# A change to a kernel

A Trainium2 kernel in raw Bass. Each change is traced through the code before it is run; then its result is given, and at the end why.

## The inputs

From the reference program:

~~~python
kernel_name = 'mk_macaron_d1_jaxref_r8_b701f2'
~~~

The reference program's inputs, by name, type and shape:

~~~text
L0_attn_x: float32 [16, 256, 128]
L0_attn_Wq: float32 [128, 512]
L0_attn_Wkv: float32 [128, 128]
L0_attn_Wo: float32 [512, 128]
L0_attn_norm_w: float32 [128]
L0_attn_norm_b: float32 [128]
L0_attn_out_norm_w: float32 [128]
L0_attn_out_norm_b: float32 [128]
L0_ffn_norm1_w: float32 [128]
L0_ffn_norm2_w: float32 [128]
L0_ffn_Wq: float32 [128, 128]
L0_ffn_Wdkv: float32 [64, 128]
L0_ffn_Wuk: float32 [128, 64]
L0_ffn_Wuv: float32 [128, 64]
L0_ffn_Wo: float32 [128, 128]
L0_ffn_ln_g: float32 [64]
L0_ffn_ln_b: float32 [64]
L0_ffn_gate_w: float32 [4, 128]
L0_ffn_gate_b: float32 [4]
L0_ffn_W1: float32 [4, 512, 128]
L0_ffn_b1: float32 [4, 512]
L0_ffn_W2: float32 [4, 128, 512]
L0_ffn_b2: float32 [4, 128]
~~~

## The kernel

This version passes the check below. Parts that the changes do not touch are left out, as marked.

~~~python
from contextlib import ExitStack
import concourse.bass as bass
import numpy as np
from concourse import mybir
F32 = mybir.dt.float32
F32R = mybir.dt.float32r
BF16 = mybir.dt.bfloat16
ALU = mybir.AluOpType
ACT = mybir.ActivationFunctionType
AX = mybir.AxisListType
P = 128
NB, SEQ, D = 16, 256, 128
NT = NB * SEQ // P
# ... lines 14 to 19 stand in the diff
AH, AD = 8, 64
EPS5, EPS6 = 1e-5, 1e-6
BIG = 1e30
GRP = 4
MSCALE = float(MD) ** -0.5
# ... lines 25 to 27 left out
def due(count):
    return max(count, 0) if is_int(count) else count
def value(eng, count):
    return due(count) if is_int(count) else eng.to_reg(count)
def cols(start, size):
    return slice(start, start + size) if is_int(start) else bass.ds(start, size)
def words(view):
    return view.bitcast(F32)
class Tiles:
    pass
def setup_phase(nc, T, A, sem):
    loaded = {name: sem(f"load_{name}") for name in ("x", "small", "w1", "w2")}
    step = sem("setup_step")
    zeroed = sem("setup_zeroed")
    tiles = ExitStack()
    def own(name, shape, dt=F32):
# ... lines 44 to 47 left out
    rows = own("rows", [GR, 2 + 2 * NE])
# ... lines 49 to 51 left out
    small = [
        (T.norm1, A["norm1"]), (T.wdkv, A["wdkv"]), (T.wq, A["wq"]), (T.wq_swap, A["wq_swap"]),
        (T.ln_g, A["ln_g"]), (T.ln_b, A["ln_b"]), (T.wuk, A["wuk"]), (T.wuk_swap, A["wuk_swap"]),
        (T.wuv, A["wuv"]), (T.wo, A["wo"]), (T.cos, A["cos"]), (T.sin, A["sin"]),
        (T.norm2, A["norm2"]), (T.gate, A["gate"]), (T.gate_b, A["gate_b"].to_broadcast([P, NE])),
        (rows, A["gate_sel"]),
        (T.awq, A["awq"]), (T.awk, A["awk"]), (T.awv, A["awv"]), (T.awo, A["awo"]),
# ... lines 59 to 64 stand in the diff
        def _(sp):
            sp.dma_start(T.X[:, :].rearrange("p (t d) -> p t d", d=D),
                         A["x"].rearrange("b (k p) d -> p (b k) d", p=P)).then_inc(loaded["x"], 16)
            sp.dma_start(w1[:, :], A["w1"]).then_inc(loaded["w1"], 16)
            sp.dma_start(w2[:, :], A["w2"]).then_inc(loaded["w2"], 16)
            sp.wait_ge(loaded["x"], 16)
# ... lines 71 to 78 left out
        def _(pool):
# ... lines 80 to 82 left out
            pool.memset(T.neg[:, :, :], 0.0).then_inc(zeroed, 1)
            pool.wait_ge(zeroed, 1)
            for m in (T.ident, T.ident_bf):
                pool.affine_select(out=m[:, :], in_=m[:, :], compare_op=ALU.not_equal, fill=1.0, base=0,
# ... lines 87 to 113 stand in the diff
            dve.tensor_copy(T.b2_rows[:, :], part[:, HID:HID + D])
# ... lines 115 to 130 stand in the diff
        self.bn = sem("mla_bn")
        self.stats = sem("mla_stats")
        self.veps = sem("mla_veps")
        self.rnorm = sem("mla_rnorm")
        self.u = sem("mla_u")
        self.turn = {k: sem(f"mla_{k}_ready") for k, _ in MISC_TURNS}
        self.taken = {k: sem(f"mla_{k}_taken") for k, _ in MISC_TURNS}
# ... lines 138 to 141 left out
        self.latn = sem("mla_latn")
        self.rot = sem("mla_rot")
# ... lines 144 to 150 stand in the diff
        self.mx_done = [sem(f"mla_mx_done{v}") for v in range(MX_BANKS)]
        self.st_full = [sem(f"mla_st_full{s}") for s in range(ST_BANKS)]
        self.exp = [sem(f"mla_exp{s}") for s in range(ST_BANKS)]
# ... lines 154 to 157 left out
def mla_phase(nc, T, S, base):
    tiles = ExitStack()
    with tiles:
        def sb(name, shape, dt=F32):
            return tiles.enter_context(nc.sbuf_tensor(f"mla{base}_{name}", shape, dt))
# ... lines 163 to 175 left out
        latn = sb("latn", [P, KT, LAT])
        latT = sb("latT", [LAT, SEQ])
# ... lines 178 to 185 stand in the diff
        mt_lo = sb("mt_lo", [MH, SEQ], F32R)
        pr = sb("pr", [P, RING, 512])
        ot = sb("ot", [P, 2, GRP, SEQ])
# ... lines 189 to 205 stand in the diff
            here = [(k, i + o) for k, o in MISC_TURNS if ok(i + o)]
            at = [k for k, _ in here].index(kind)
            if at:
                return here[at - 1]
            if is_int(i):
                old = [(k, i - 1 + o) for k, o in MISC_TURNS if ok(i - 1 + o)]
                return old[-1] if old else None
            return MISC_TURNS[-1][0], i + (MISC_TURNS[-1][1] - 1)
        first = 3 if base == 0 else 1
        def run(eng, iteration):
            for i in range(-3, first):
                iteration(i, i % 2)
            pairs = (NB - 3 - first) // 2
            with eng.Fori(0, pairs) as j:
                iteration(j * 2 + first, 1)
                iteration(j * 2 + (first + 1), 0)
            for i in range(2 * pairs + first, NB + 1):
# ... lines 223 to 245 stand in the diff
            def scale_factors(b):
                count0 = value(pool, n(b))
                count1 = value(pool, n(b - 1))
# ... lines 249 to 252 left out
                pool.tensor_scalar(veps[:, 1, :], mv[:, :, 1], 1.0 + EPS6, EPS5 * EPS6,
                                   ALU.mult, ALU.add).then_inc(S.veps, 1)
                pool.wait_ge(S.veps, due(n(b)))
                pool.tensor_tensor(rs[:, :, :], veps[:, :, :], T.neghalf[:, :, 0:KT], ALU.pow).then_inc(S.rnorm, 1)
            def latent_factors(b):
                count0 = value(pool, n(b))
                count1 = value(pool, n(b - 1))
                pool.wait_ge(T.made, 1)
                pool.wait_ge(S.lat_stats, count0)
                pool.wait_ge(S.latn, count1)
# ... lines 263 to 278 stand in the diff
                pool.wait_ge(T.made, 1)
                pool.wait_ge(S.exp[s % ST_BANKS], count0)
# ... lines 281 to 284 left out
                ins = pool.affine_select(out=view, in_=view, compare_op=ALU.is_ge, fill=0.0, base=0,
                                         pattern=[[0, view.shape[1]], [1, P]], channel_multiplier=-1)
                if s % 3 == 2:
                    ins.then_inc(S.masked[s // 3], 1)
            def iteration(i, par):
# ... lines 290 to 302 stand in the diff
        def _(act):
            def copy_out(kind, b, dst, src, func=ACT.Copy, **kw):
                act.wait_ge(S.turn[kind], due(n(b)))
                act.activation(dst, src, func, **kw).then_inc(S.taken[kind], 1)
            def exponentials(b, s):
                act.wait_ge(S.st_full[s % ST_BANKS], due(nu(b, s, ST_BANKS)))
                if s >= RING:
                    act.wait_ge(S.ov_full[(s - RING) // 3], due(n(b)))
# ... lines 311 to 322 stand in the diff
                        act.wait_ge(S.turn["q"], due(n(i + 1)))
                        copy_out("un_t", i + 2, unT[:, :], misc[:, 0:SEQ], scale=T.norm1[:, 0:1])
                    if s == 2 and ok(i - 1):
                        take_products(i - 1, 3, 1 - par)
                    if s == 4 and ok(i + 2):
                        act.wait_ge(S.turn["v"], due(n(i + 1)))
                        copy_out("latent_t", i + 2, latT[:, :], misc[0:LAT, 0:SEQ], ACT.Identity,
# ... lines 330 to 351 stand in the diff
        @block.vector
        def _(dve):
            def row_stats(b):
                for k in range(KT):
                    ins = dve.bn_stats(st6[:, k, :], X[:, cols(b * SEQ + k * D, D)])
                ins.then_inc(S.bn, 1)
                count0 = value(dve, n(b))
                dve.wait_ge(T.made, 1)
                dve.wait_ge(S.bn, count0)
                for k in range(KT):
                    ins = dve.bn_aggr(mv[:, k, :], st6[:, k, :])
                ins.then_inc(S.stats, 1)
            def norm_rows(b):
                dve.wait_ge(S.rnorm, due(n(b)))
                dve.wait_ge(S.turn["un_t"], due(n(b - 1)))
                for k in range(KT):
                    at = cols(b * SEQ + k * D, D)
                    dve.tensor_scalar(U[:, at], X[:, at], mv[:, k, 0:1], rs[:, 0, k:k + 1],
                                      ALU.subtract, ALU.mult)
                    ins = dve.tensor_scalar(un[:, k, :], X[:, at], mv[:, k, 0:1], rs[:, 1, k:k + 1],
                                            ALU.subtract, ALU.mult)
                ins.then_inc(S.u, 1)
            def latent_stats(b):
                dve.wait_ge(S.turn["latent"], due(n(b)))
                dve.tensor_copy(lat[:, :, :], misc[:, 0:KT * LAT].rearrange("p (k c) -> p k c", k=KT))\
                    .then_inc(S.taken["latent"], 1)
                dve.wait_ge(S.taken["latent"], due(n(b)))
# ... lines 379 to 387 left out
            def norm_latents(b):
                dve.wait_ge(S.lat_rnorm, due(n(b)))
                dve.wait_ge(S.turn["latent_t"], due(n(b - 1)))
                for k in range(KT):
                    ins = dve.tensor_scalar(latn[:, k, :], lat[:, k, :], lmv[:, k, 0:1], lrs[:, k:k + 1],
                                            ALU.subtract, ALU.mult)
# ... lines 394 to 400 stand in the diff
            def place_values(b, buf):
                dve.wait_ge(S.taken["v"], due(n(b)))
                dve.wait_ge(S.ov_full[GRP - 1], due(n(b - 2)))
                dve.tensor_copy(va[buf][:, :, :, 0:MD], vst[:, :, :, :]).then_inc(S.va, 1)
            def norm_heads(b, k):
                kind = f"head_t{k}"
                heads = misc[:, :].rearrange("p (h c) -> p h c", c=MW)
                dve.wait_ge(S.turn[kind], due(n(b)))
                dve.reciprocal(rec[:, k, :], heads[:, :, MD]).then_inc(S.recip[k], 1)
                dve.wait_ge(S.recip[k], due(n(b)))
                dve.wait_ge(S.turn["out_t"], due(n(b - 1)))
                dve.tensor_tensor(on[:, k, :, :], heads[:, :, 0:MD],
                                  rec[:, k, :].unsqueeze(2).to_broadcast([P, MH, MD]), ALU.mult)\
                    .then_inc(S.taken[kind], 1)
            def maxima(b, v):
# ... lines 416 to 458 stand in the diff
            def turn(kind, b, buf):
                if kind == "un_t":
                    pe.wait_ge(S.u, due(n(b)))
                    for k in range(KT):
                        ins = pe.transpose(misc[:, k * P:(k + 1) * P], un[:, k, :], T.ident[:, :])
                elif kind == "latent":
                    pe.wait_ge(S.taken["un_t"], due(n(b)))
# ... lines 466 to 475 left out
                elif kind == "k":
                    pe.wait_ge(S.taken["latent_t"], due(n(b)))
# ... lines 478 to 491 left out
                elif kind == "out_t":
                    pe.wait_ge(S.taken["head_t0"], due(n(b)))
                    pe.wait_ge(S.taken["head_t1"], due(n(b)))
# ... lines 495 to 497 left out
                elif kind == "wo":
                    pe.wait_ge(S.taken["out_t"], due(n(b)))
# ... lines 500 to 502 left out
                else:
                    pe.wait_ge(S.mx_done[(SLOTS - 1) % MX_BANKS], due(nu(b, SLOTS - 1, MX_BANKS)))
                    for k in range(KT):
                        ins = pe.transpose(misc[0:MH, k * P:(k + 1) * P], mx[:, k, :], T.ident[:, :])
# ... lines 507 to 513 stand in the diff
                heads = [4 * g + 2 * part, 4 * g + 2 * part + 1] if part < 2 else [4 * g + m for m in range(4)]
                t0 = 0 if part < 2 else P
# ... lines 516 to 537 stand in the diff
            def value_products(b, g, buf):
                if g == 0:
                    pe.wait_ge(S.va, due(n(b)))
# ... lines 541 to 545 left out
                for kt in range(KT):
                    for m in range(GRP):
                        h = 4 * g + m
                        s = 3 * g + (m // 2 if kt == 0 else 2)
                        size = SEQ - kt * P
                        at = (m % 2 if kt == 0 else m) * size
                        ins = pe.matmul(ov[g % 2][MW * m:MW * (m + 1), kt * P:SEQ], va[buf][:, kt, h, :],
                                        pr[:, s % RING, at:at + size], start=(kt == 0), stop=(kt == KT - 1),
                                        skip_group_check=True)
# ... lines 555 to 562 stand in the diff
                            free = value(pe, n(prev[1])) if prev else None
                            if kind == "latent_t":
                                pe.wait_ge(T.made, 1)
                            if prev:
                                pe.wait_ge(S.taken[prev[0]], free)
# ... lines 568 to 577 stand in the diff
                        if ok(i + off):
                            value_products(i + off, g, (par + off) % 2)
            run(pe, iteration)
CT = 4
CN = CT * P
NC = NT // CT
# ... lines 584 to 587 left out
GR = 3 * NE
class MoeSems:
    def __init__(self, sem):
# ... lines 591 to 598 left out
        self.xt = sem("moe_xt")
# ... lines 600 to 615 left out
def moe_phase(nc, T, S, base, out=None):
    tiles = ExitStack()
    with tiles:
        def sb(name, shape, dt=F32):
            return tiles.enter_context(nc.sbuf_tensor(f"moe{base}_{name}", shape, dt))
# ... lines 621 to 645 left out
        X, U = T.X, T.U
        def ok(c):
            return not is_int(c) or 0 <= c < NC
        def n(c):
            return c + (base + 1)
        def m(c, q):
            return (c + base) * (NQ // HR) + (q // HR + 1)
        def run(eng, iteration):
            first = 3 if base == 0 else 1
# ... lines 655 to 663 left out
        def _(sp):
            if out is None:
                return
            rows = out.rearrange("(c b) (k p) d -> c p (b k) d", p=P, b=NB // NC)
            for c in range(NC):
                sp.wait_ge(S.x, n(c))
                sp.dma_start(rows[c], X[:, c * CN:(c + 1) * CN].rearrange("p (t d) -> p t d", d=D))\
                    .then_inc(S.stored, 16)
            sp.wait_ge(S.stored, 16 * NC)
# ... lines 673 to 717 left out
        def _(dve):
# ... lines 719 to 740 left out
            def choose(c):
                def step(k):
# ... lines 743 to 752 left out
                dve.wait_ge(S.pick, step(3))
                dve.tensor_copy(seen[:, :, 1], eq[:, :, 0]).then_inc(S.pick, 1)
                for e in (1, 2):
                    dve.wait_ge(S.pick, step(3 + e))
                    dve.tensor_tensor(seen[:, :, e + 1], seen[:, :, e], eq[:, :, e], ALU.max)\
                        .then_inc(S.pick, 1)
                dve.wait_ge(S.pick, step(6))
# ... lines 760 to 763 left out
            def finish(c):
                dve.wait_ge(S.yt_ready, due(n(c)))
                at = cols(c * CN, CN)
                dve.tensor_tensor(total[:, :], yt[:, :], U[:, at], ALU.add).then_inc(S.sum, 1)
# ... lines 768 to 791 left out
        def _(pe):
# ... lines 793 to 816 left out
            def iteration(i, par):
                for q in range(NQ):
# ... lines 819 to 838 left out
                    if q == 8 and ok(i + 1):
                        c = i + 1
                        pe.wait_ge(S.xt, due(n(c)))
# ... lines 842 to 853 left out
PR4 = 4
PAIRS = AH // 2
# ... lines 856 to 863 stand in the diff
        self.stats = sem("mqa_stats")
        self.sum_eps = sem("mqa_sum_eps")
# ... lines 866 to 868 left out
        self.turn = {k: sem(f"mqa_{k}_ready") for k, _ in MISC_ORDER}
        self.taken = {k: sem(f"mqa_{k}_taken") for k, _ in MISC_ORDER}
# ... lines 871 to 876 left out
        self.mx = [sem(f"mqa_mx{n}") for n in range(2)]
# ... lines 878 to 892 left out
def mqa_phase(nc, T, S):
    tiles = ExitStack()
    with tiles:
        def sb(name, shape, dt=F32):
            return tiles.enter_context(nc.sbuf_tensor(f"mqa_{name}", shape, dt))
# ... lines 898 to 927 left out
        qp = [pb(f"q{n}") for n in range(2)]
        misc = pb("misc")
        block = tiles.enter_context(nc.Block("mqa"))
        X = T.X
        def ok(b):
            return not is_int(b) or 0 <= b < NB
        def n(b):
            return b + 1
        def nh(b, h):
# ... lines 937 to 941 left out
        def before(i, kind):
            here = [(k, i + o) for k, o in MISC_ORDER if ok(i + o)]
            at = [k for k, _ in here].index(kind)
# ... lines 945 to 950 left out
        def run(eng, iteration):
            first = 3
# ... lines 953 to 960 left out
        def take(eng, copy, b, h):
            eng.wait_ge(S.pt_full[h % 2], due(nh(b, h)))
            if h >= PR4:
                eng.wait_ge(S.ov_full[(h - PR4) // 2 % 2], due(np_(b, (h - PR4) // 2)))
            else:
                eng.wait_ge(S.ov_full[(h + AH - PR4) // 2 % 2], due(np_(b - 1, (h + AH - PR4) // 2)))
            copy(pt[:, h % PR4, :, :].rearrange("p t q -> p (t q)"), ptp[:, :]).then_inc(S.pt_sb[h % 2], 1)
        @block.gpsimd
        def _(pool):
# ... lines 970 to 988 left out
            def finish(b):
                pool.wait_ge(S.o_norm, due(n(b)))
                row = lambda t: t[:, :].unsqueeze(1).to_broadcast([P, KT, D])
# ... lines 992 to 995 left out
                at = cols(b * SEQ, SEQ)
# ... lines 997 to 1016 left out
        def _(act):
# ... lines 1018 to 1040 left out
            def iteration(i, par):
                for s in range(AH):
# ... lines 1043 to 1069 left out
                    if s in PAIR_SLOTS:
                        off, p = PAIR_SLOTS[s]
# ... lines 1072 to 1075 left out
        def _(dve):
            def row_stats(b):
                for k in range(KT):
                    ins = dve.bn_stats(st6[:, k, :], X[:, cols(b * SEQ + k * D, D)])
                ins.then_inc(S.bn, 1)
                count0 = value(dve, n(b))
                dve.wait_ge(T.made, 1)
                dve.wait_ge(S.bn, count0)
                for k in range(KT):
                    ins = dve.bn_aggr(mv[:, k, :], st6[:, k, :])
                ins.then_inc(S.stats, 1)
            def norm_rows(b):
                dve.wait_ge(S.rnorm, due(n(b)))
                dve.wait_ge(S.turn["xt"], due(n(b - 1)))
                for k in range(KT):
                    ins = dve.tensor_scalar(xn[:, k, :], X[:, cols(b * SEQ + k * D, D)], mv[:, k, 0:1],
                                            rs[:, k:k + 1], ALU.subtract, ALU.mult)
                ins.then_inc(S.xn, 1)
# ... lines 1094 to 1108 left out
            def out_rows(b):
                dve.wait_ge(S.turn["wo"], due(n(b)))
                dve.tensor_copy(o_sb[:, :, :].rearrange("p k d -> p (k d)"), misc[:, 0:KT * D])\
                    .then_inc(S.taken["wo"], 1)
                dve.wait_ge(S.taken["wo"], due(n(b)))
# ... lines 1114 to 1129 left out
            def iteration(i, par):
                for s in range(AH):
                    if ok(i):
                        maximum(i, s)
                    if s == 3 and ok(i + 1):
# ... lines 1135 to 1137 left out
                        dve.scalar_tensor_tensor(k_lo[buf][:, :], misc[:, 0:SEQ], ASCALE,
                                                 k_hi[buf][:, :].bitcast(F32), op0=ALU.mult, op1=ALU.subtract)\
                            .then_inc(S.taken["kv"], 1)
# ... lines 1141 to 1160 left out
        def _(pe):
            def scores(b, h, buf):
                s = h % 2
                pe.wait_ge(S.q, due(nq(b, h // 2)))
                if h == 0:
                    pe.wait_ge(S.taken["kv"], due(n(b)))
                pe.wait_ge(S.exp[s], due(nh(b, h) - 1))
                for t in range(KT):
# ... lines 1169 to 1171 left out
                    ins = pe.matmul(out, q, k_hi[buf][:, :], start=False, stop=(t == KT - 1),
                                    skip_group_check=True)
                ins.then_inc(S.s_full[s], 1)
            def transposes(b, h):
                s = h % 2
                pe.wait_ge(S.pn[s], due(nh(b, h)))
                pe.wait_ge(S.pt_sb[1 - s], due(nh(b, h - 1) if h else nh(b - 1, AH - 1)))
                for kt in range(KT):
                    for t in range(KT):
                        at = kt * SEQ + t * P
# ... lines 1182 to 1184 left out
            def value_products(b, p, buf):
                for s in range(2):
                    pe.wait_ge(S.pt_sb[s], due(nh(b, 2 * p + s)))
                pe.wait_ge(S.ov_sb[p % 2], due(np_(b, p) - 1))
                for kt in range(KT):
                    for m in range(2):
                        ins = pe.matmul(ovp[p % 2][AD * m:AD * (m + 1), 0:SEQ], vals[buf][:, kt, :],
                                        pt[:, (2 * p + m) % PR4, kt, :], start=(kt == 0), stop=(kt == KT - 1),
                                        skip_group_check=True)
                ins.then_inc(S.ov_full[p % 2], 1)
            def turn(kind, b):
# ... lines 1196 to 1204 left out
                else:
                    for r in range(2):
                        pe.wait_ge(S.ov_sb[r], due(np_(b, PAIRS - 2 + r)))
                    for k in range(KT):
                        for p in range(PAIRS):
                            ins = pe.matmul(misc[:, k * D:(k + 1) * D], oT[:, p, k * P:(k + 1) * P],
                                            T.awo[:, p * D:(p + 1) * D], start=(p == 0), stop=(p == PAIRS - 1))
                return ins
            def iteration(i, par):
# ... lines 1214 to 1221 stand in the diff
                                pe.wait_ge(S.taken[prev[0]], due(n(prev[1])))
                            turn(kind, i + off).then_inc(S.turn[kind], 1)
                    if s in Q_SLOTS and ok(i + 1):
                        b, p = i + 1, Q_SLOTS[s]
                        pe.wait_ge(S.taken["xt"], due(n(b)))
# ... lines 1227 to 1237 left out
                    if s in PAIR_SLOTS:
                        off, p = PAIR_SLOTS[s]
# ... lines 1240 to 1242 left out
def rotary_tables():
    half = MD // 2
    inv_freq = (np.float32(1.0) / np.float32(10000.0) ** (np.arange(half, dtype=np.float32) / np.float32(half)))
    angle = np.arange(SEQ, dtype=np.float32)[:, None] * inv_freq[None, :].astype(np.float32)
# ... lines 1247 to 1259 stand in the diff
        for e in range(NE):
            row = out[part * NE + e]
            row[0] = -1.0 if part > 0 else 0.0
            row[1] = -1.0 if part > 1 else 0.0
# ... lines 1264 to 1291 left out
def build(nc, A, out):
    ctx = ExitStack()
    with ctx:
        def sb(name, shape, dt=F32):
            return ctx.enter_context(nc.sbuf_tensor(name, shape, dt))
        def sem(name):
            return ctx.enter_context(nc.semaphore(name))
        T = Tiles()
        T.made = sem("made")
        T.X = sb("X", [P, NT * D])
        T.U = sb("U", [P, NT * D])
        T.wq, T.wq_swap = sb("wq", [D, P]), sb("wq_swap", [D, P])
        T.wuk, T.wuk_swap = sb("wuk", [LAT, P]), sb("wuk_swap", [LAT, P])
# ... lines 1305 to 1312 stand in the diff
        T.w2_hi, T.w2_lo = sb("w2_hi", [P, NQ * D], F32R), sb("w2_lo", [P, NQ * D], F32R)
        T.gate_rows, T.b2_rows = sb("gate_rows", [GR, NQ * P], BF16), sb("b2_rows", [GR, D], BF16)
        T.awq, T.awk, T.awv = sb("awq", [D, AH * P]), sb("awk", [D, P]), sb("awv", [D, AD])
        T.awo = sb("awo", [P, PAIRS * D])
        T.norm_w, T.norm_b = sb("norm_w", [D, 1]), sb("norm_b", [D, 1])
        T.out_w, T.out_b = sb("out_w", [P, D]), sb("out_b", [P, D])
        T.neghalf = sb("neghalf", [P, 2, KT])
        T.ident, T.ident_bf = sb("ident", [P, P]), sb("ident_bf", [P, P], BF16)
        T.neg = sb("neg", [P, 4, P], BF16)
# ... lines 1322 to 1339 left out
~~~

## The check

Each version is built for the chip and then run in the instruction-level simulator with its race detector on. The run must end, and the outputs must be finite and agree with the reference within bounds. A version can fail by a data race, a semaphore race, a deadlock, NaN or inf, wrong values, a read of memory that it has not written, or a refusal by the build. The simulator fills memory that was never written with NaN and refuses most reads of bytes that still belong to an earlier tile.

## Change 1, to the kernel above

~~~diff
--- before.py
+++ after.py
@@ -14,6 +14,7 @@
 KT = SEQ // P
 MH, MD = 16, 8
 MW = 32
+HH = MH // 2
 LAT = 64
 NE, HID = 4, 512
 HC = HID // P
@@ -59,6 +60,9 @@
         (T.norm_w, A["norm_w"]), (T.norm_b, A["norm_b"]),
         (T.out_w, A["out_w"].to_broadcast([P, D])), (T.out_b, A["out_b"].to_broadcast([P, D])),
     ]
+    def ones_under_keys(eng, buf):
+        rows = T.stack[buf][4 * MD:4 * MD + 2, :].bitcast(F32).rearrange("p (h c) -> p h c", h=MH)
+        eng.memset(rows[:, :, SEQ:2 * SEQ], 1.0)
     small_count = 16 * (len(small) + 6)
     with tiles, nc.Block("setup") as block:
         @block.sync
@@ -87,27 +91,27 @@
                                    pattern=[[-1, P]], channel_multiplier=1)
             pool.affine_select(out=T.neg[:, :, :], in_=T.neg[:, :, :], compare_op=ALU.is_ge, fill=-BIG, base=0,
                                pattern=[[0, 4], [-1, P]], channel_multiplier=1).then_inc(T.made, 1)
-            for buf in range(2):
-                pool.memset(T.kstack[buf][:, :].bitcast(F32), 0.0).then_inc(zeroed, 1)
-            pool.wait_ge(zeroed, 3)
-            for buf in range(2):
-                pool.memset(T.kstack[buf][4 * MD:4 * MD + 2, :].bitcast(F32), 1.0)
+            pool.memset(T.stack[1][:, :].bitcast(F32), 0.0).then_inc(zeroed, 1)
+            pool.wait_ge(zeroed, 2)
+            ones_under_keys(pool, 1)
         @block.vector
         def _(dve):
+            dve.memset(T.stack[0][:, :].bitcast(F32), 0.0).then_inc(step, 1)
+            dve.wait_ge(step, 1)
+            ones_under_keys(dve, 0)
             for buf in range(2):
-                dve.memset(T.qstack[buf][:, :].bitcast(F32), 0.0)
                 dve.memset(T.va[buf][:, :, :, :], 1.0)
             dve.wait_ge(loaded["small"], small_count)
             dve.tensor_copy(near[:, :], bias[:, :]).then_inc(step, 1)
-            dve.wait_ge(step, 1)
+            dve.wait_ge(step, 2)
             dve.scalar_tensor_tensor(rest[:, :], near[:, :], rows[:, 0:1], bias[:, :], op0=ALU.mult, op1=ALU.add)\
                 .then_inc(step, 1)
-            dve.wait_ge(step, 2)
+            dve.wait_ge(step, 3)
             dve.tensor_copy(near[:, :], rest[:, :]).then_inc(step, 1)
-            dve.wait_ge(step, 3)
+            dve.wait_ge(step, 4)
             dve.scalar_tensor_tensor(part[:, :], near[:, :], rows[:, 1:2], rest[:, :], op0=ALU.mult, op1=ALU.add)\
                 .then_inc(step, 1)
-            dve.wait_ge(step, 4)
+            dve.wait_ge(step, 5)
             for e in range(NE):
                 dve.tensor_scalar(T.gate_rows[:, e * HID:(e + 1) * HID], part[:, 0:HID],
                                   rows[:, 2 + e:3 + e], rows[:, 2 + NE + e:3 + NE + e], ALU.mult, ALU.add)
@@ -115,16 +119,19 @@
             for k, (name, w, hi, lo) in enumerate((("w1", w1, T.w1_hi, T.w1_lo), ("w2", w2, T.w2_hi, T.w2_lo))):
                 dve.wait_ge(loaded[name], 16)
                 dve.tensor_copy(hi[:, :], w[:, :]).then_inc(step, 1)
-                dve.wait_ge(step, 5 + k)
+                dve.wait_ge(step, 6 + k)
                 dve.tensor_tensor(lo[:, :], w[:, :], hi[:, :].bitcast(F32), ALU.subtract)
-MISC_TURNS = [("un_t", 2), ("latent", 2), ("q", 2), ("head_t0", -1), ("latent_t", 2), ("k", 2), ("v", 2),
-              ("head_t1", -1), ("out_t", -1), ("wo", -1), ("max_t", 1)]
-MAX_UNITS = {3: (0, 1), 4: (2, 3), 5: (4, 5), 6: (6, 7), 7: (8, 9), 8: (10, 11)}
+LATENT_MISC = {0: ("un_t", 2), 1: ("latent", 2), 2: ("q", 2), 3: ("head_t0", -1), 4: ("latent_t", 2), 5: ("k", 2),
+              6: ("head_t1", -1), 7: ("out_t", -1), 8: ("max_t", 1), 9: ("v", 2), 11: ("wo", -1)}
+MISC_TURNS = [LATENT_MISC[s] for s in sorted(LATENT_MISC)]
+UNITS = [unit for half in range(2) for unit in
+         [(half * HH + 4 * m, 4, 0) for m in range(2)] + [(half * HH + 2 * m, 2, 1) for m in range(4)]]
+MAX_SLOTS = {0: (0, 1), 1: (2,), 2: (3, 4), 3: (5,), 4: (6, 7), 5: (8, 9), 6: (10,), 7: (11,)}
 VALUE_SLOTS = {1: (-1, 3), 4: (0, 0), 7: (0, 1), 10: (0, 2)}
 SLOTS = 12
 MX_BANKS, ST_BANKS = 2, 3
 RING = 6
-STACK_DMAS = 9 * 16
+STACK_DMAS = 5 * 16
 MAXROW_DMAS = 2 * 16
 class MlaSems:
     def __init__(self, sem):
@@ -144,7 +151,7 @@
         self.hi = sem("mla_hi")
         self.lo = sem("mla_lo")
         self.va = sem("mla_va")
-        self.stack = sem("mla_stack")
+        self.stack = [sem(f"mla_stack{n}") for n in range(2)]
         self.maxrow = sem("mla_maxrow")
         self.mt_hi = sem("mla_mt_hi")
         self.mx_full = [sem(f"mla_mx_full{v}") for v in range(MX_BANKS)]
@@ -178,8 +185,8 @@
         t_cos = sb("t_cos", [P, 2, SEQ])
         t_sin = sb("t_sin", [P, 2, SEQ])
         rot = sb("rot", [P, 2, SEQ])
-        hi = sb("hi", [P, 2, SEQ], F32R)
-        lo = sb("lo", [P, 2, SEQ], F32R)
+        parts = sb("parts", [P, 4, SEQ], F32R)
+        hi, lo = parts[:, 0:3:2, :], parts[:, 1:4:2, :]
         vst = sb("vst", [P, KT, MH, MD])
         mx = sb("mx", [P, KT, MH])
         mt_hi = sb("mt_hi", [MH, SEQ], F32R)
@@ -189,17 +196,25 @@
         rec = sb("rec", [P, KT, MH])
         on = sb("on", [P, KT, MH, MD])
         onT = sb("onT", [D, SEQ])
-        qs, ks, va = T.qstack, T.kstack, T.va
+        va = T.va
         st = [pb(f"st{n}") for n in range(3)]
         mxp = [pb(f"mxp{n}") for n in range(2)]
         ov = [pb(f"ov{n}") for n in range(2)]
         misc = pb("misc")
         block = tiles.enter_context(nc.Block(f"mla{base}"))
         X, U = T.X, T.U
+        def queries(buf, h, first=0, size=SEQ):
+            return T.stack[buf][:, h * 2 * SEQ + first:h * 2 * SEQ + first + size]
+        def keys(buf, h, first=0, size=SEQ):
+            return T.stack[buf][:, (h * 2 + 1) * SEQ + first:(h * 2 + 1) * SEQ + first + size]
+        def query_rows(buf, row, rows, h, heads):
+            return words(T.stack[buf][row:row + rows, :].rearrange("p (h c) -> p h c", h=MH)[:, h:h + heads, 0:SEQ])
         def ok(b):
             return not is_int(b) or 0 <= b < NB
         def n(b):
             return b + (base + 1)
+        def nr(b, which):
+            return (b + base) * 2 + (which + 1)
         def nu(b, unit, banks):
             return (b + base) * (SLOTS // banks) + (unit // banks + 1)
         def before(i, kind):
@@ -223,23 +238,23 @@
                 iteration(i, i % 2)
         @block.sync
         def _(sp):
+            def stack(b, half, buf):
+                last = (SLOTS // 2) * (half + 1) - 1
+                sp.wait_ge(S.st_full[last % ST_BANKS], due(nu(b - 2, last, ST_BANKS)))
+                sp.wait_ge(S.mx_full[0], due(nu(b - 1, half * SLOTS // 2, MX_BANKS)))
+                sp.dma_start(query_rows(buf, 4 * MD, 2, half * HH, HH), query_rows(buf, 4 * MD + 2, 2, half * HH, HH))\
+                    .then_inc(S.stack[half], 16)
+                rows = slice(half * HH * MD, (half + 1) * HH * MD)
+                at = slice(half * HH * 2 * SEQ, (half + 1) * HH * 2 * SEQ)
+                for r, (q, k) in enumerate(((0, 2), (1, 2), (0, 3), (1, 3))):
+                    if r < 2:
+                        sp.wait_ge((S.hi, S.lo)[r], due(nr(b, 1)))
+                    sp.dma_start(words(T.stack[buf][r * MD:(r + 1) * MD, at]), words(parts[rows, q:k + 1:k - q, :]))\
+                        .then_inc(S.stack[half], 16)
             def iteration(i, par):
-                if ok(i + 1):
-                    b, buf = i + 1, 1 - par
-                    sp.wait_ge(S.mt_hi, due(n(b)))
-                    sp.wait_ge(S.taken["max_t"], due(n(b)))
-                    sp.dma_start(words(qs[buf][4 * MD:4 * MD + 1, :]), words(mt_hi[:, :])).then_inc(S.maxrow, 16)
-                    sp.dma_start(words(qs[buf][4 * MD + 1:4 * MD + 2, :]), words(mt_lo[:, :])).then_inc(S.maxrow, 16)
                 if ok(i + 2):
-                    b, buf = i + 2, par
-                    sp.wait_ge(S.hi, due(n(b)))
-                    sp.wait_ge(S.lo, due(n(b)))
-                    sp.wait_ge(S.st_full[(SLOTS - 1) % ST_BANKS], due(nu(b - 2, SLOTS - 1, ST_BANKS)))
-                    for r, (qp, kp) in enumerate(((hi, hi), (lo, hi), (hi, lo), (lo, lo))):
-                        sp.dma_start(words(qs[buf][r * MD:(r + 1) * MD, :]), words(qp[:, 0, :])).then_inc(S.stack, 16)
-                        sp.dma_start(words(ks[buf][r * MD:(r + 1) * MD, :]), words(kp[:, 1, :])).then_inc(S.stack, 16)
-                    sp.dma_start(words(qs[buf][4 * MD:4 * MD + 2, :]), words(ks[buf][4 * MD + 2:4 * MD + 4, :]))\
-                        .then_inc(S.stack, 16)
+                    for half in range(2):
+                        stack(i + 2, half, par)
             run(sp, iteration)
         @block.gpsimd
         def _(pool):
@@ -263,16 +278,17 @@
                 pool.tensor_scalar(lveps[:, :], lmv[:, :, 1], EPS5, None, ALU.add).then_inc(S.lat_veps, 1)
                 pool.wait_ge(S.lat_veps, due(n(b)))
                 pool.tensor_tensor(lrs[:, :], lveps[:, :], T.neghalf[:, 0, 0:KT], ALU.pow).then_inc(S.lat_rnorm, 1)
-            def rotate(b):
-                pool.wait_ge(S.taken["q"], due(n(b)))
-                pool.wait_ge(S.taken["k"], due(n(b)))
-                pool.wait_ge(S.hi, due(n(b - 1)))
-                pool.wait_ge(S.lo, due(n(b - 1)))
-                pool.tensor_tensor(rot[:, :, :], t_cos[:, :, :], t_sin[:, :, :], ALU.add).then_inc(S.rot, 1)
-            def lower(b):
-                pool.wait_ge(S.hi, due(n(b)))
-                pool.wait_ge(S.stack, due(n(b - 1) * STACK_DMAS))
-                pool.tensor_tensor(lo[:, :, :], rot[:, :, :], hi[:, :, :].bitcast(F32),
+            def rotate(b, which):
+                pool.wait_ge(S.taken["qk"[which]], due(n(b)))
+                pool.wait_ge(S.hi, due(nr(b - 1, which)))
+                pool.wait_ge(S.lo, due(nr(b - 1, which)))
+                pool.tensor_tensor(rot[:, which, :], t_cos[:, which, :], t_sin[:, which, :], ALU.add)\
+                    .then_inc(S.rot, 1)
+            def lower(b, which):
+                pool.wait_ge(S.hi, due(nr(b, which)))
+                for half in range(2):
+                    pool.wait_ge(S.stack[half], due(n(b - 1) * STACK_DMAS))
+                pool.tensor_tensor(lo[:, which, :], rot[:, which, :], hi[:, which, :].bitcast(F32),
                                    ALU.subtract).then_inc(S.lo, 1)
             def causal(b, s):
                 count0 = value(pool, nu(b, s, ST_BANKS))
@@ -290,13 +306,13 @@
                 for s in range(SLOTS):
                     if ok(i):
                         causal(i, s)
-                    if s == 2 and ok(i + 2):
+                    if s == 1 and ok(i + 2):
                         latent_factors(i + 2)
-                    if s == 6 and ok(i + 2):
-                        rotate(i + 2)
-                    if s == 8 and ok(i + 2):
-                        lower(i + 2)
-                    if s == 10 and ok(i + 3):
+                    if s in (2, 5) and ok(i + 2):
+                        rotate(i + 2, (2, 5).index(s))
+                    if s in (4, 6) and ok(i + 2):
+                        lower(i + 2, (4, 6).index(s))
+                    if s == 8 and ok(i + 3):
                         scale_factors(i + 3)
             run(pool, iteration)
         @block.scalar
@@ -311,12 +327,21 @@
                 else:
                     act.wait_ge(S.ov_full[(s + SLOTS - RING) // 3], due(n(b - 1)))
                 act.activation(pr[:, s % RING, :], st[s % 3][:, :], ACT.Exp, scale=MSCALE).then_inc(S.exp[s % ST_BANKS], 1)
+            def upper(b, which):
+                act.wait_ge(S.rot, due(nr(b, which)))
+                for half in range(2):
+                    act.wait_ge(S.stack[half], due(n(b - 1) * STACK_DMAS))
+                act.activation(hi[:, which, :], rot[:, which, :], ACT.Copy).then_inc(S.hi, 1)
             def take_products(b, g, par):
                 act.wait_ge(S.ov_full[g], due(n(b)))
                 act.wait_ge(S.turn["head_t1"], due(n(b - 1) if g == GRP - 1 else n(b - 2)))
                 act.activation(ot[:, par, g, :], ov[g % 2][:, 0:SEQ], ACT.Copy).then_inc(S.ov_taken[g], 1)
             def iteration(i, par):
                 for s in range(SLOTS):
+                    if s == 8 and ok(i + 1):
+                        act.wait_ge(S.turn["max_t"], due(n(i + 1)))
+                        act.wait_ge(S.maxrow, due(n(i) * MAXROW_DMAS))
+                        act.activation(mt_hi[:, :], misc[0:MH, 0:SEQ], ACT.Copy).then_inc(S.mt_hi, 1)
                     if ok(i):
                         exponentials(i, s)
                     if s == 0 and ok(i + 2):
@@ -330,22 +355,21 @@
                                  scale=T.ln_g[:, 0:1], bias=T.ln_b[:, 0:1])
                     if s == 5 and ok(i):
                         take_products(i, 0, par)
-                    if s == 6 and ok(i + 2):
+                    if s == 7 and ok(i - 1):
+                        act.wait_ge(S.turn["wo"], due(n(i - 2)))
+                        copy_out("out_t", i - 1, onT[:, :], misc[:, 0:SEQ])
+                    if s in (3, 6) and ok(i + 2):
+                        upper(i + 2, (3, 6).index(s))
+                    if s == 9 and ok(i + 1):
+                        b, buf = i + 1, 1 - par
+                        act.wait_ge(S.taken["max_t"], due(n(b)))
+                        act.dma_start(query_rows(buf, 4 * MD, 1, 0, MH), words(mt_hi[:, :])).then_inc(S.maxrow, 16)
+                        act.dma_start(query_rows(buf, 4 * MD + 1, 1, 0, MH), words(mt_lo[:, :])).then_inc(S.maxrow, 16)
+                    if s == 9 and ok(i + 2):
                         act.wait_ge(S.va, due(n(i + 1)))
                         copy_out("v", i + 2, vst[:, :, :, :].rearrange("p k h d -> p (k h d)"), misc[:, 0:SEQ])
-                    if s == 7 and ok(i + 2):
-                        act.wait_ge(S.rot, due(n(i + 2)))
-                        act.wait_ge(S.stack, due(n(i + 1) * STACK_DMAS))
-                        act.activation(hi[:, :, :], rot[:, :, :], ACT.Copy).then_inc(S.hi, 1)
                     if s == 8 and ok(i):
                         take_products(i, 1, par)
-                    if s == 8 and ok(i - 1):
-                        act.wait_ge(S.turn["wo"], due(n(i - 2)))
-                        copy_out("out_t", i - 1, onT[:, :], misc[:, 0:SEQ])
-                    if s == 10 and ok(i + 1):
-                        act.wait_ge(S.turn["max_t"], due(n(i + 1)))
-                        act.wait_ge(S.maxrow, due(n(i) * MAXROW_DMAS))
-                        act.activation(mt_hi[:, :], misc[0:MH, 0:SEQ], ACT.Copy).then_inc(S.mt_hi, 1)
                     if s == 11 and ok(i):
                         take_products(i, 2, par)
             run(act, iteration)
@@ -394,7 +418,7 @@
                 ins.then_inc(S.latn, 1)
             def rotary_products(kind, which, b):
                 dve.wait_ge(S.turn[kind], due(n(b)))
-                dve.wait_ge(S.rot, due(n(b - 1)))
+                dve.wait_ge(S.rot, due(nr(b - 1, which)))
                 dve.tensor_tensor(t_cos[:, which, :], misc[:, 0:SEQ], T.cos[:, :], ALU.mult)
                 dve.tensor_tensor(t_sin[:, which, :], misc[:, SEQ:2 * SEQ], T.sin[:, :], ALU.mult)\
                     .then_inc(S.taken[kind], 1)
@@ -416,43 +440,43 @@
                 dve.wait_ge(S.mx_full[v % MX_BANKS], due(nu(b, v, MX_BANKS)))
                 if v == 0:
                     dve.wait_ge(S.turn["max_t"], due(n(b - 1)))
-                nh = 4 if v < 4 else 2
-                out = mx[:, 0, 4 * v:4 * v + 4] if v < 4 else mx[:, 1, 2 * (v - 4):2 * (v - 4) + 2]
-                dve.tensor_reduce(out, mxp[v % 2][:, :].rearrange("p (h k) -> p h k", h=nh), AX.X, ALU.max,
+                h, nh, t = UNITS[v]
+                dve.tensor_reduce(mx[:, t, h:h + nh], mxp[v % 2][:, :].rearrange("p (h k) -> p h k", h=nh), AX.X, ALU.max,
                                   negate=True).then_inc(S.mx_done[v % MX_BANKS], 1)
             def iteration(i, par):
                 for s in range(SLOTS):
+                    if s == 0 and ok(i + 3):
+                        row_stats(i + 3)
                     if s == 1 and ok(i + 2):
                         latent_stats(i + 2)
                     if s == 2 and ok(i + 2):
                         rotary_products("q", 0, i + 2)
-                        norm_latents(i + 2)
-                    if s == 2 and ok(i + 1):
+                    if s == 7 and ok(i + 1):
                         place_values(i + 1, 1 - par)
                     if s == 3 and ok(i - 1):
                         norm_heads(i - 1, 0)
+                    if s == 3 and ok(i + 2):
+                        norm_latents(i + 2)
                     if s == 5 and ok(i + 2):
                         rotary_products("k", 1, i + 2)
-                    if s == 7 and ok(i - 1):
+                    if s == 6 and ok(i - 1):
                         norm_heads(i - 1, 1)
-                    if s == 9 and ok(i - 1):
-                        b = i - 1
-                        dve.wait_ge(S.turn["wo"], due(n(b)))
-                        at = cols(b * SEQ, SEQ)
-                        dve.tensor_tensor(U[:, at], misc[:, 0:SEQ], U[:, at], ALU.add).then_inc(S.taken["wo"], 1)
-                    if s == 10 and ok(i + 1):
+                    if s == 8 and ok(i + 1):
                         b = i + 1
                         dve.wait_ge(S.mt_hi, due(n(b)))
                         dve.wait_ge(S.maxrow, due(n(b - 1) * MAXROW_DMAS))
                         dve.tensor_tensor(mt_lo[:, :], misc[0:MH, 0:SEQ], mt_hi[:, :].bitcast(F32),
                                           ALU.subtract).then_inc(S.taken["max_t"], 1)
+                    if s == 10 and ok(i + 3):
+                        norm_rows(i + 3)
+                    if s == 11 and ok(i - 1):
+                        b = i - 1
+                        dve.wait_ge(S.turn["wo"], due(n(b)))
+                        at = cols(b * SEQ, SEQ)
+                        dve.tensor_tensor(U[:, at], misc[:, 0:SEQ], U[:, at], ALU.add).then_inc(S.taken["wo"], 1)
                     if ok(i + 1):
-                        for v in MAX_UNITS.get(s, ()):
+                        for v in MAX_SLOTS.get(s, ()):
                             maxima(i + 1, v)
-                    if s == 9 and ok(i + 3):
-                        row_stats(i + 3)
-                    if s == 11 and ok(i + 3):
-                        norm_rows(i + 3)
             run(dve, iteration)
         @block.tensor
         def _(pe):
@@ -507,7 +531,8 @@
                 return ins
             def transposed_scores(b, s, buf):
                 if s == 0:
-                    pe.wait_ge(S.stack, due(n(b) * STACK_DMAS))
+                    for half in range(2):
+                        pe.wait_ge(S.stack[half], due(n(b) * STACK_DMAS))
                     pe.wait_ge(S.maxrow, due(n(b) * MAXROW_DMAS))
                 pe.wait_ge(S.exp[s % ST_BANKS], due(nu(b, s, ST_BANKS) - 1))
                 g, part = divmod(s, 3)
@@ -516,22 +541,19 @@
                 size = SEQ - t0
                 for m, h in enumerate(heads):
                     ins = pe.matmul(st[s % 3][:, m * size:(m + 1) * size],
-                                    ks[buf][:, h * SEQ + t0:h * SEQ + t0 + P],
-                                    qs[buf][:, h * SEQ + t0:(h + 1) * SEQ],
+                                    keys(buf, h, t0, P), queries(buf, h, t0, size),
                                     start=(m == 0), stop=(m == len(heads) - 1), skip_group_check=True)
                 ins.then_inc(S.st_full[s % ST_BANKS], 1)
             def plain_scores(b, v, buf):
-                if v == 0:
-                    pe.wait_ge(S.stack, due(n(b) * STACK_DMAS))
+                h, nh, t = UNITS[v]
+                if v % (SLOTS // 2) == 0:
+                    pe.wait_ge(S.stack[h // HH], due(n(b) * STACK_DMAS))
                 pe.wait_ge(S.mx_done[v % MX_BANKS], due(nu(b, v, MX_BANKS) - 1))
                 bank = mxp[v % 2]
-                t, heads = (0, range(4 * v, 4 * v + 4)) if v < 4 else (1, range(2 * v - 8, 2 * v - 6))
                 size = (t + 1) * P
-                for m, h in enumerate(heads):
-                    pe.matmul(bank[:, m * size:(m + 1) * size], qs[buf][:, h * SEQ + t * P:h * SEQ + (t + 1) * P],
-                              ks[buf][:, h * SEQ:h * SEQ + size], start=(m == 0), stop=False,
-                              skip_group_check=True)
-                nh = len(heads)
+                for m in range(nh):
+                    pe.matmul(bank[:, m * size:(m + 1) * size], queries(buf, h + m, t * P, P),
+                              keys(buf, h + m, 0, size), start=(m == 0), stop=False, skip_group_check=True)
                 pe.matmul(bank[:, :].rearrange("p (h k) -> p h k", h=nh)[:, :, size - P:size], T.ident_bf[:, :],
                           T.neg[:, 0:nh, :], start=False, stop=True, skip_group_check=True)\
                     .then_inc(S.mx_full[v % MX_BANKS], 1)
@@ -555,8 +577,10 @@
                 ins.then_inc(S.ov_full[g], 1)
             def iteration(i, par):
                 for s in range(SLOTS):
-                    if s < len(MISC_TURNS):
-                        kind, off = MISC_TURNS[s]
+                    if ok(i):
+                        transposed_scores(i, s, par)
+                    if s in LATENT_MISC:
+                        kind, off = LATENT_MISC[s]
                         if ok(i + off):
                             prev = before(i, kind)
                             turned = value(pe, n(i + off))
@@ -568,10 +592,8 @@
                             if kind == "latent_t":
                                 pe.wait_ge(S.latn, turned)
                             turn(kind, i + off, (par + off) % 2).then_inc(S.turn[kind], 1)
-                    if ok(i):
-                        transposed_scores(i, s, par)
                     if ok(i + 1):
-                        for v in MAX_UNITS.get(s, ()):
+                        for v in MAX_SLOTS.get(s, ()):
                             plain_scores(i + 1, v, 1 - par)
                     if s in VALUE_SLOTS:
                         off, g = VALUE_SLOTS[s]
@@ -856,8 +878,8 @@
 PT_LAG = 2
 Q_SLOTS = {3: 0, 5: 1, 6: 2, 7: 3}
 PAIR_SLOTS = {4: (0, 0), 6: (0, 1), 0: (-1, 2), 2: (-1, 3)}
-MISC_SLOTS = {0: ("xt", 1), 2: ("kv", 1), 4: ("wo", -1)}
-MISC_ORDER = [MISC_SLOTS[s] for s in sorted(MISC_SLOTS)]
+MULTI_MISC = {0: ("xt", 1), 2: ("kv", 1), 4: ("wo", -1)}
+MISC_ORDER = [MULTI_MISC[s] for s in sorted(MULTI_MISC)]
 class MqaSems:
     def __init__(self, sem):
         self.bn = sem("mqa_bn")
@@ -1214,8 +1236,8 @@
                 for s in range(AH):
                     if ok(i):
                         scores(i, s, par)
-                    if s in MISC_SLOTS:
-                        kind, off = MISC_SLOTS[s]
+                    if s in MULTI_MISC:
+                        kind, off = MULTI_MISC[s]
                         if ok(i + off):
                             prev = before(i, kind)
                             if prev:
@@ -1247,13 +1269,14 @@
     cos, sin = np.cos(angle).T, np.sin(angle).T
     cos8 = np.concatenate([cos, cos])
     sin8 = np.concatenate([-sin, sin])
-    return (np.ascontiguousarray(np.repeat(cos8, MH, axis=0), dtype=np.float32),
-            np.ascontiguousarray(np.repeat(sin8, MH, axis=0), dtype=np.float32))
+    rows = lambda a: np.ascontiguousarray(np.tile(np.repeat(a, HH, axis=0), (2, 1)), dtype=np.float32)
+    return rows(cos8), rows(sin8)
 def by_dim(w, swap=False):
     w = w.reshape(MH, MD, w.shape[1])
     if swap:
         w = np.concatenate([w[:, MD // 2:], w[:, :MD // 2]], axis=1)
-    return np.ascontiguousarray(w.transpose(2, 1, 0).reshape(w.shape[2], MH * MD))
+    w = w.reshape(2, HH, MD, w.shape[2])
+    return np.ascontiguousarray(w.transpose(3, 0, 2, 1).reshape(w.shape[3], MH * MD))
 def gate_rows_select():
     out = np.zeros((GR, 2 + 2 * NE), np.float32)
     for part in range(3):
@@ -1305,8 +1328,7 @@
         T.wuv, T.wo, T.wdkv = sb("wuv", [LAT, D]), sb("wo", [D, D]), sb("wdkv", [D, LAT])
         T.cos, T.sin = sb("cos", [P, SEQ]), sb("sin", [P, SEQ])
         T.norm1, T.ln_g, T.ln_b = sb("norm1", [D, 1]), sb("ln_g", [LAT, 1]), sb("ln_b", [LAT, 1])
-        T.qstack = [sb(f"qstack{n}", [P, MH * SEQ], F32R) for n in range(2)]
-        T.kstack = [sb(f"kstack{n}", [P, MH * SEQ], F32R) for n in range(2)]
+        T.stack = [sb(f"stack{n}", [P, MH * 2 * SEQ], F32R) for n in range(2)]
         T.va = [sb(f"va{n}", [P, KT, MH, MW]) for n in range(2)]
         T.norm2, T.gate, T.gate_b = sb("norm2", [D, 1]), sb("gate", [D, NE]), sb("gate_b", [P, NE])
         T.w1_hi, T.w1_lo = sb("w1_hi", [D, NQ * P], F32R), sb("w1_lo", [D, NQ * P], F32R)
~~~

### Trace

1. Hunks in order.
 - Constants: HH=8.
 - Setup: `T.stack[0]` is zeroed by the Vector engine and `T.stack[1]` by Pool; ones go under the key columns; `step` and `zeroed` are renumbered.
 - Tables: LATENT_MISC, UNITS, MAX_SLOTS; STACK_DMAS is 80.
 - Semaphores: `stack` becomes a pair.
 - Tiles: `parts` [128,4,256] replaces hi and lo; views `queries`, `keys`, `query_rows`; counter `nr`.
 - Sync: `stack` per half; the maxrow DMAs leave this queue.
 - Pool: rotate and lower per q or k, with new slots.
 - Scalar: `upper` per q or k, mt_hi at slot 8, maxrow DMAs and v at slot 9, out_t at 7.
 - Vector: slots moved; `rot` wait uses `nr`; maxima use UNITS.
 - PE: transposed scores go before the turn; operands use the new views.
 - MQA: a rename. Host: cos, sin and by_dim are reordered.

2. Setup counts. Pool raises `zeroed` to 1 with T.neg, then to 2 with stack[1], and waits for 2 before `ones_under_keys(pool, 1)`. On Vector, `step` runs: memset 1, near 2, rest 3, near 4, part 5, w1 6, w2 7. The waits are 1, 2, 3, 4, 5 and `6 + k`. They match. The ones land in partitions 32 and 33, columns 256..511 of each 512-column head; the start partition is 32. Lines 71 to 78 are not printed and no `step` wait in them can be judged.

3. Layout. Is the DMA permutation right? by_dim gives partition half*64 + d*8 + h. Source `parts[rows, q:k+1:k-q, :]` is 64 x 2 x 256 = 32768 elements. Destination is 8 partitions x 4096 = 32768. In flat order, row d, head h, then 256 query and 256 key columns: this is exactly `h * 2 * SEQ` and `(h * 2 + 1) * SEQ`. The slices are 0:3:2 → {0,2}, 1:3:1 → {1,2}, 0:4:3 → {0,3}, 1:4:2 → {1,3}. With hi = {0,2} and lo = {1,3}, these are (q hi,k hi), (q lo,k hi), (q hi,k lo), (q lo,k lo), the old four. The tables repeat each dim row 8 times and tile twice, which agrees with the partitions.

4. Rows 32 and 33. Are the zeros real? The zero-fill copies query rows 34:36 over 32:34. Rows 34 and 35 get only the setup memset: the stack DMAs end at row 31, maxrow writes rows 32 and 33, and ones touch key columns only. Every row up to 127 is written by the memset, so no NaN enters the 128-row contraction.

5. Reuse of a stack buffer. Half 0 of batch b waits `st_full` for unit 5 of b-2: 5%3=2, count 4(b-2+base)+2. Units 0..5 are groups 0 and 1, heads 0..7. The Trainium skill states that matmuls complete in program order, so earlier plain and transposed reads are done too. Half 1 waits unit 11, which covers heads 8..15. The maxrow DMAs of b-2 were waited for by `transposed_scores` at s=0, so the zero-fill is ordered after them.

6. Could DMAs of two batches mix in one stack semaphore? The Trainium skill warns that a shared count can be filled by a later DMA's partial increments. `sp.wait_ge(S.mx_full[0], ...nu(b - 1, half * SLOTS // 2...` answers: unit 0 (count 6(b-1+base)+1) or unit 6 (+4) of b-1 was issued only after PE passed `S.stack[h // HH]` at 80*n(b-1). UNITS[6] is (8,4,0), so it guards half 1. Thus batch b adds nothing until b-1 is whole. For b=0 with base 0 the wait is due(-5)=0. Five DMAs of 16 make 80.

7. parts, rot, t_cos. S.hi, S.lo and S.rot go up twice a batch, q first. `upper` and `lower` both wait for both halves at 80*n(b-1) before overwriting parts; `lower` also waits hi nr(b,which), which implies rot. rotate waits hi and lo nr(b-1,which) before overwriting rot. `rotary_products` waits rot nr(b-1,which) before overwriting t_cos. The DMAs wait hi and lo at nr(b,1), both values. Each hazard has its wait.

8. maxrow on the Scalar queue. Is mt_hi landed before `act.dma_start`? Act waits `taken["max_t"]`, raised by Vector after `S.mt_hi`, so both rows are complete. Next overwrite of either waits maxrow n(b-1)*32. Plain scores of b precede, since max_t waits mx_done of unit 11, and those scores waited for stack(b). The destination [1,16,256] and source [16,256] both hold 4096 elements.

9. misc order. Turns are un_t, latent, q, head_t0, latent_t, k, head_t1, out_t, max_t, v, wo, and `before` uses the same list. At i=-2: un_t, latent, q, latent_t, k, v of batch 0. At i=-1 max_t(0) sits before v(1). At i=0, un_t(2) follows v(1). In the loop, un_t waits ("wo", i-2), raised at Vector slot 11 of iteration i-1. At i=16 only head_t0, head_t1, out_t and wo of 15 remain. Readers are on Scalar or Vector, behind these counts; mt_lo waits mt_hi, so max_t's two readers do not collide in the bank.

10. Does slot movement close a cycle? Middle trip:
 - PE 0 needs maxrow(i) (act slot 9 of i-1) and stack[0](i+1) (sp of i-1).
 - act 3 `upper` q ← Pool 2 ← Vector 2 ← PE 2; Pool 4 lower ← act 3.
 - PE 4 latent_t ← Vector 3 norm_latents ← Pool 1; head_t0 ← act 2 taking group 3 ← PE 1.
 - act 6 upper k ← Pool 5 ← Vector 5 ← PE 5; exp 6 ← ov_full[0] at PE 4, needing masked[0] from Pool slot 2.
 - PE 7 group 1 ← masked[1], Pool causal 5, before rotate k; it needs act 5 only.
 - PE 8 max_t ← act 7 out_t ← PE 7; ← Vector 7 unit 11. act 8 mt_hi precedes exp 8, and PE 8 itself needs only exp unit 5.
 - PE 9 v ← Vector 8; act 9 v ← va(i+1) from Vector 7.
 - PE 11 wo ← act 9 and out_t; Vector 10 ← Pool 8, whose stats came at Vector 0.
 No chain returns to its start. sp of iteration i waits for mx_full(i+1) units 0 and 6, PE slots 0 and 4, which need DMAs of the previous trip.

11. Moved statistics. row_stats(i+3) at slot 0 overwrites mv; norm_rows(i+2), earlier on Vector, waited rnorm(i+2), so Pool's read of mv had ended. place_values(i+1) at slot 7 precedes value_products(i+1,0) in the next trip and waits ov_full[3] of i-1, from PE slot 1. It reads vst, which act overwrites only after `S.va` n(i+1).

12. Plain scores. The t=0 units are 4 x 128 columns, t=1 units 2 x 256; both fill 512. `mx[:, t, h:h+nh]` covers 16 heads for both tiles over 12 units. Bank alternation v%2 agrees with mx_done. Space: two stacks of 32 KiB replace four of 16 KiB, and parts (4 KiB) equals hi plus lo.

13. Weighing. No printed line leaves a hazard open. The riskiest new access is the early zero-fill of query rows 32 and 33 with the split stack counts; the `st_full` and `mx_full[0]` waits close it. Remaining doubt lies in builder handling of stepped tile slices and three-dimensional DMA views, and in unprinted lines. The forecast is a pass.

Verdict before the run: it passes the check (chance of passing: 82 in 100).

### Result

The version failed with a data race.

~~~text
PsumBankConflict: PSUM bank conflict (core 0): PE WRITE(mla16_misc) and the earlier Activation READ(mla16_misc) both use PSUM bank 7, partitions 0-31, and nothing orders them: the earlier instruction is Activation instruction #1175 and engine PE is only synchronized with Activation instructions through #1172.
Prior Instruction I-10123 : ACT Activation wait:S[mla_v_ready]>=19 out=[dt.float32@mla16_vst_set:[[256, 128], [1, 256]]] in=[dt.float32@mla16_misc_set:[[512, 128], [1, 256]], 0, 1, 0] func=ActivationFunctionType.Copy  update:S[mla_v_taken]++1
Current Instruction I-11406 :  PE Matmult wait:S[mla_u]>=R[PE_tmp_11400] out=[dt.float32@mla16_misc_set:[[512, 128], [1, 128]]] in=[dt.float32@ident_set:[[128, 128], [1, 128]], dt.float32@mla16_un_set:[[256, 128], [1, 128]]] start_tensor_calc=True stop_tensor_calc=True is_transpose=True tile_size=(128, 128) tile_position=(0, 0) 
~~~

## Trying a fix

PE's `un_t` transpose overwrites `mla16_misc` while Activation #1175 may still read it. PE is synchronized with Activation only through #1172. The reader waits `mla_v_ready` >= 19; with base 16, `n(b)` is `b + 17`, so it is the `v` copy of batch 2, taken at `i = 0`. Its successor is `un_t` of batch 3 at `i = 1`. As `first` is 1 there, that trip is inside the Fori. For a symbolic `i`, `before` returns the last table entry, now `("wo", i - 2)`: `wo` of batch -1, count 16, already reached by the previous phase. The old last entry, `max_t`, named batch 1, which existed. Appending `wo` with offset -1 set this off; step 9 recounted only later trips. `un_t` must also wait for `v` of `b - 1`, its real predecessor there. Setting `first` to 3 is another cure, but would unroll more. `MISC_ORDER` also ends in `wo`, but MQA starts at 3.

~~~diff
--- before.py
+++ after.py
@@ -483,4 +483,5 @@
             def turn(kind, b, buf):
                 if kind == "un_t":
+                    pe.wait_ge(S.taken["v"], due(n(b - 1)))
                     pe.wait_ge(S.u, due(n(b)))
                     for k in range(KT):
~~~

At `i = 1` the new wait asks `taken["v"]` for 19, which only the copy of batch 2 supplies, so the read precedes the transpose. Elsewhere `v` of `b - 1` was issued one iteration earlier and needs nothing from the new `un_t`, so no cycle arises. Batch 0 waits for base, already reached. The next `v` follows this wait in PE order, so the count stays clean. Later trips of the base-16 phase could still hide a second fault; no other printed wait shows one. Chance of passing: 90 in 100.

The patched version passed the check.

The run confirms the missing order: with `un_t` waiting for `taken["v"]` of `b - 1`, the check ends clean; the patched version was not run on a chip. The patch cures the fault and gives up nothing: on other trips that order already followed through PE's earlier turns. `before`, or `first`, is another place to mend. Two corrections: "step 9 recounted only later trips" is false, since it lists -2, -1 and 0; and `wo` was not new to the list, it moved last.

## Why change 1 failed

The rule that decides the case stands in `before`: the predecessor that it returns for a loop index is taken from the table without the `ok` test, so at the first trip it must be a turn that has already run, unless another wait orders the last reader of `misc`, as the patch's does. A count left by the base-0 layer satisfies a wait for one that did not. Before the change `("max_t", 1)` stood last, and at the loop's first trip it named a turn of i=0, issued after v.

A chip could be harmed: the Trainium skill says a TensorE write and a ScalarE read of one bank and quadrant at the same time raise `PSUM_COLLISION`, and the read mostly gets wrong data. Not run.

The trace in hindsight. Step 9 went wrong: "In the loop, un_t waits ("wo", i-2), raised at Vector slot 11 of iteration i-1." It assumed that iteration i-1 had a wo. Its trips were -2, -1, 0 and 16; it never put in the loop's first index for the second layer. At i=0 `if s == 11 and ok(i - 1)` skips the raise of `taken["wo"]`, as PE's `if ok(i + off)` skips the turn.

Step 9's close, that readers are "behind these counts", was therefore untested for base 16, and step 13's "No printed line leaves a hazard open" falls with it. The counts in steps 5, 6 and 12 recount correctly, and the slice sets of step 3 do too.

To carry over. When a change reorders a turn list whose last entry a loop uses as predecessor, evaluate that predecessor at the loop's first index for every base: check that the turn really ran and that its count is not already met by an earlier layer, or that another wait orders the last reader.
